# A change to a kernel

A Trainium2 kernel in raw Bass. Each change is traced through the code before it is run; then its result is given, and at the end why.

## The inputs

The reference program's inputs, by name, type and shape:

~~~text
x: float32 [1, 1024, 128]
ctx_1024: float32 [1, 6404, 128]
mask_BxSxS2_bk1: bool [1, 1024, 6404]
L0_xattn_Wq: float32 [128, 128]
L0_xattn_bq: float32 [128]
L0_xattn_Wk: float32 [128, 128]
L0_xattn_bk: float32 [128]
L0_xattn_Wv: float32 [128, 128]
L0_xattn_bv: float32 [128]
L0_xattn_Wo: float32 [128, 128]
L0_xattn_bo: float32 [128]
L0_ffn_gate_w: float32 [8, 128]
L0_ffn_w1: float32 [512, 8, 128]
L0_ffn_b1: float32 [8, 512]
L0_ffn_w2: float32 [128, 8, 512]
L0_ffn_b2: float32 [8, 128]
~~~

## The kernel

This version passes the check below. Parts that the changes do not touch are left out, as marked.

~~~python
import concourse.bass as bass
from concourse import mybir
from contextlib import ExitStack
F32 = mybir.dt.float32
BF16 = mybir.dt.bfloat16
U8 = mybir.dt.uint8
U16 = mybir.dt.uint16
I32 = mybir.dt.int32
ACT = mybir.ActivationFunctionType
ALU = mybir.AluOpType
AX = mybir.AxisListType
P = 128
S, D, H = 1024, 128, 16
HD = D // H
S2 = 6404
E, F = 8, 512
QT = S // P
FT = F // P
T = -(-S2 // P)
PAD = T * P - S2
KW = T * P
SCALE = float(HD) ** -0.5
BIG = 2.0 ** 100
EPS = 1e-5
FOLD_STEPS = 7
GATE_STEPS = 18
COMBOS = [(0, 0), (1, 0), (2, 0), (0, 1), (1, 1), (0, 2), (1, 2)]
NC = 2 * len(COMBOS)
KEY_RUNS = [(8, 3), (32, 2), (48, 2)]
KEY_DMAS = 2 * len(KEY_RUNS)
G = H // 2
CHUNKS = -(-T // 4)
BF16_ONES = 1.0 + 0x3F80 / 2.0 ** 23
BOUND = 40.0
CTX_CUTS = [(1, 12), (12, 24), (24, 36), (36, T)]
def build(nc, x, ctx_in, mask, Wq, bq, Wk, bk, Wv, bv, Wo, bo, gate_w, w1, b1, w2, b2, out):
    with ExitStack() as es:
        def sb(name, shape, dt):
            return es.enter_context(nc.sbuf_tensor(name, shape, dt))
        def sem(name):
            return es.enter_context(nc.semaphore(name))
        kparts_dram = nc.dram_tensor("kparts_dram", (3, P, P), BF16, kind="Internal").ap()
        qparts_dram = nc.dram_tensor("qparts_dram", (3, P, S), BF16, kind="Internal").ap()
# ... lines 44 to 49 left out
        arenaC = sb("arenaC", [P, 1664], F32)
        wT = sb("wT", [P, 4, D], F32)
        wk_turned = sb("wk_turned", [P, D], F32)
        bk_turned = sb("bk_turned", [1, D], F32)
        gateT = sb("gateT", [P, E], F32)
        b1T = sb("b1T", [P, FT, E], F32)
        b2_sb = sb("b2_sb", [E, D], F32)
        w1T = sb("w1T", [P, E, FT, P], F32)
        w2T = sb("w2T", [P, E, FT, D], F32)
        brow = sb("brow", [1, 4, D], F32)
        ones = sb("ones", [P, 512], F32)
        ident = sb("ident", [P, P], F32)
        identb = sb("identb", [P, P], BF16)
        nbig = sb("nbig", [P, P], BF16)
        maskT = sb("maskT", [P, 2, S], BF16)
        stat = sb("stat", [P, 5, QT], F32)
        keys = sb("keys", [P, G, P], BF16)
        keys_in = sb("keys_in", [P, G, P], BF16)
        vcur = sb("vcur", [P, H, 32], F32)
        cnt4 = sb("cnt4", [P, 2, T], F32)
        tcol = sb("tcol", [64, 5], F32)
        headsel = sb("headsel", [P, H], BF16)
        bkcol = sb("bkcol", [P, 1], F32)
        norms = sb("norms", [H, 4], F32)
        bound = sb("bound", [1, 5], F32)
        tri = sb("tri", [64, 64], F32)
        iota_s = sb("iota_s", [64, 64], F32)
        iota_p = sb("iota_p", [64, 1], F32)
        hot = sb("hot", [64, 64], F32)
        plan = sb("plan", [1, 72], I32)
        iota_e = sb("iota_e", [P, QT * E], F32)
        peak = maskT[:, :, :].rearrange("p a q -> p (a q)").bitcast(F32)
        tmax = peak[:, 0:128].rearrange("p (w g t) -> p w g t", g=G, t=QT)
        rmax = peak[:, 768:896].rearrange("p (w g t) -> p w g t", g=G, t=QT)
        mres = peak[:, 128:384].rearrange("p (a k) -> p a k", a=2)
        mparts = peak[:, 384:576].bitcast(BF16).rearrange("p (c k) -> p c k", c=3)
        mpT = peak[:, 576:768].bitcast(BF16).rearrange("p (c k) -> p c k", c=3)
        xn = arenaA[:, 0:1024].rearrange("p (t d) -> p t d", d=D)
        sq = arenaA[:, 1024:2048].rearrange("p (t d) -> p t d", d=D)
# ... lines 89 to 101 left out
        cT = arenaC[:, 512:640]
# ... lines 103 to 107 left out
        kparts = arenaC[:, 1152:1344].bitcast(BF16).rearrange("p (c k) -> p c k", c=3)
        kres = arenaC[:, 640:768].rearrange("p (a k) -> p a k", a=1)
        s2row = arenaC[0:1, 768:896]
        vnext = arenaC[:, 896:1024]
# ... lines 112 to 116 left out
        after = ctx_sb[:, :, :].rearrange("p t d -> p (t d)")
# ... lines 118 to 124 left out
        epi_e = after[0:E, 3072:4096]
        nmax = early[:, 2688:2720].rearrange("p (a h) -> p a h", a=2)
        squares = early[:, 2176:2688].bitcast(BF16).rearrange("p (b k) -> p b k", b=2)
        hT = masks_f32[:, 0:8192].rearrange(
            "p (b t q) -> p b t q", b=2, t=FT)
        maskw = mask_u8[:, :, :].bitcast(I32)
        bank = es.enter_context(nc.psum_tensor("bank", [P, 8, 512], F32))
        maskT_ps = bank[:, 7, :].bitcast(BF16)
        b6 = bank[:, 6, :]
        sizes = bank[:, 4:6, :].rearrange("p a (t h) -> p (a t) h", h=H)
        names = ("x_in w_in row_in gate_in b1_in b2_in w1_in w2_in ctx_in ctxpad pad const ln sqrt xnT_ps xT_sb "
                 "q_ps q_sb qw qr qzero wt_ps wt_sb wtb_ps wtb_sb and_ cs_ps cs_sb pl_ps pl_sb plan_ready m_cb "
                 "m_ct m_ctsb m_kv m_kch m_kw m_kr m_mb m_qk m_red m_max m_fin m_finT m_finsb shift cb ct ctsb kv "
                 "kch kw kr vc mb mt mc vn fold or_ qk ex pv ac u_ps u_dve cq_ps cq_sb at_ps x2s ln2 sqrt2 x2T_ps "
                 "x2T_sb lg gt gtexp gT_ps gT_sb hps hact yps yacc b2ps outs vinit sp_at pool_at dve_at pe_at hs "
                 "qn_ps kn_ps bd bd_ps bd_sqrt bd_row kones sqr cc_ps cc_sb kk_ps wk_sb s2 bias kzero vzero "
                 "kc m_kc").split()
        s = {n: sem(n) for n in names}
        ctx_in_s = [sem(f"ctx_in{k}") for k in range(len(CTX_CUTS))]
        mask_in = [sem(f"mask_in{t}") for t in range(QT)]
        block = es.enter_context(nc.Block())
        @block.sync
        def _(sp):
            sp.dma_start(x_sb[:, :, :], x.rearrange("a (p t) d -> p (a t) d", t=QT)).then_inc(s["x_in"], 16)
            for i, w in enumerate((Wq, Wk, Wv, Wo)):
                sp.dma_start(wraw[:, i, :], w).then_inc(s["w_in"], 16)
            sp.dma_start(bkcol[:, :], bk.rearrange("(n a) -> n a", a=1)).then_inc(s["row_in"], 16)
            for i, b in enumerate((bq, bk, bv, bo)):
                sp.dma_start(brow[0:1, i, :], b.rearrange("(a n) -> a n", a=1)).then_inc(s["row_in"], 16)
            c = ctx_in[0, P - PAD:S2, :].rearrange("(t p) d -> p t d", p=P)
            for k, (t0, t1) in enumerate(CTX_CUTS):
# ... lines 156 to 168 left out
            def key_rows(i, chain, written, read, copied):
                sp.wait_ge(chain, i * 4 + 4)
                sp.dma_start(kparts_dram.rearrange("c p k -> p c k"), kparts[:, :, :]).then_inc(written, 16)
                sp.wait_ge(written, i * 16 + 16)
                sp.sem_inc(s["sp_at"], 1)
                sp.wait_ge(copied, i + 1)
                sp.sem_inc(s["sp_at"], 1)
                for w in range(2):
                    for row, parts in KEY_RUNS:
                        sp.dma_start(keys_in[64 * w + row:64 * w + row + HD * parts, :, :],
                                     kparts_dram.rearrange("c (d g w) k -> w (c d) g k", d=HD, w=2)[w, 0:HD * parts]).then_inc(read, 16)
# ... lines 180 to 203 left out
        def _(pool):
# ... lines 205 to 209 left out
            nc.gpsimd.affine_select(out=ident[:, :], in_=ident[:, :], compare_op=ALU.not_equal, fill=1.0,
                                    base=0, pattern=[[-1, P]], channel_multiplier=1).then_inc(s["const"], 1)
            nc.gpsimd.memset(ones[:, :], 1.0).then_inc(s["const"], 1)
            pool.wait_ge(s["const"], 3)
            nc.gpsimd.tensor_copy(identb[:, :], ident[:, :]).then_inc(s["const"], 1)
# ... lines 215 to 231 left out
            for w in range(2):
                nc.gpsimd.memset(qS[64 * w:64 * w + 8, :, :].bitcast(F32), BF16_ONES).then_inc(s["qzero"], 1)
                nc.gpsimd.memset(keys_in[64 * w:64 * w + 8, :, :].bitcast(F32), 0.0).then_inc(s["kzero"], 1)
                pool.wait_ge(s["qzero"], w + 1)
                pool.wait_ge(s["kzero"], w + 1)
            nc.gpsimd.memset(vcur[:, :, :], 0.0).then_inc(s["vzero"], 1)
            pool.wait_ge(s["vzero"], 1)
            nc.gpsimd.memset(vcur[:, :, HD:HD + 1], 1.0).then_inc(s["vinit"], 1)
            for k in range(len(CTX_CUTS)):
# ... lines 241 to 243 left out
            third = T // 3 * D
            nc.gpsimd.tensor_tensor(fold, cflat[:, 0:third], cflat[:, third:2 * third], ALU.add).then_inc(s["fold"], 1)
            pool.wait_ge(s["fold"], 1)
            nc.gpsimd.tensor_tensor(fold, fold, cflat[:, 2 * third:3 * third], ALU.add).then_inc(s["fold"], 1)
            w, k = T // 3, 2
            while w > 1:
                pool.wait_ge(s["fold"], k)
                if w % 2:
                    nc.gpsimd.tensor_tensor(fold[:, 0:D], fold[:, 0:D], fold[:, (w - 1) * D:w * D], ALU.add).then_inc(s["fold"], 1)
                    w, k = w - 1, k + 1
                    pool.wait_ge(s["fold"], k)
# ... lines 255 to 261 left out
            pool.wait_ge(s["plan_ready"], 1)
            nc.gpsimd.memset(s2row[:, :], float(S2)).then_inc(s["s2"], 1)
            n = pool.value_load(plan[0:1, 64:65], min_val=1, max_val=T)
            def tile_in(i, cb, ct, mb, mask_used, per_tile, first):
                tile = pool.value_load(plan[0:1, bass.ds(i, 1)], min_val=0, max_val=T - 1)
                pool.wait_ge(ct, i + 1)
                nc.gpsimd.tensor_copy(cbuf[:, :], ctx_sb[:, bass.ds(tile, 1), :].rearrange("p a d -> p (a d)")).then_inc(cb, 1)
                if mb is None:
                    return
                pool.wait_ge(mask_used, i * per_tile + first)
                nc.gpsimd.tensor_copy(mbf[:, :, :], mask_u8[:, :, bass.ds(tile * P, P)]).then_inc(mb, 1)
            general = pool.value_load(plan[0:1, 65:66], min_val=0, max_val=1)
            with pool.If(general):
                with pool.Fori(0, n + 1) as i:
                    tile_in(i, s["m_cb"], s["m_ct"], s["m_mb"], s["m_qk"], 16, 17)
                pool.wait_ge(s["m_ct"], n + 2)
                pool.sem_inc(s["pool_at"], 1)
                pool.wait_ge(s["m_mb"], n + 1)
                pool.sem_inc(s["pool_at"], 1)
            with pool.Fori(0, n + 1) as i:
                tile_in(i, s["cb"], s["ct"], None, None, 0, 0)
        def layer_norm(dve, xin, xout, scratch, done, sqrt_done):
            c = [0]
            def step(ins):
                c[0] += 1
                ins.then_inc(done, 1)
                dve.wait_ge(done, c[0])
            mean, var, root, inv, t1 = (stat[:, k, :] for k in range(5))
            step(nc.vector.tensor_reduce(mean, xin, axis=AX.X, op=ALU.add))
            step(nc.vector.tensor_scalar(mean, mean, 1.0 / D, None, ALU.mult))
            step(nc.vector.tensor_tensor(xout, xin, mean.rearrange("p (t a) -> p t a", a=1).broadcast_to([P, QT, D]), ALU.subtract))
            step(nc.vector.tensor_tensor(scratch, xout, xout, ALU.mult))
            step(nc.vector.tensor_reduce(var, scratch, axis=AX.X, op=ALU.add))
            step(nc.vector.tensor_scalar(var, var, 1.0 / D, EPS, ALU.mult, ALU.add))
            dve.wait_ge(sqrt_done, 1)
            step(nc.vector.reciprocal(inv, root))
            step(nc.vector.tensor_tensor(t1, var, inv, ALU.mult))
            step(nc.vector.tensor_tensor(t1, t1, root, ALU.add))
            step(nc.vector.tensor_scalar(t1, t1, 0.5, None, ALU.mult))
            step(nc.vector.reciprocal(inv, t1))
            nc.vector.tensor_tensor(xout, xout, inv.rearrange("p (t a) -> p t a", a=1).broadcast_to([P, QT, D]), ALU.mult).then_inc(done, 1)
        def parts3(dve, dst, src, res, chain, base):
            nc.vector.tensor_copy(dst[0], src).then_inc(chain, 1)
            dve.wait_ge(chain, base + 1)
            nc.vector.tensor_tensor(res[0], src, dst[0], ALU.subtract).then_inc(chain, 1)
            dve.wait_ge(chain, base + 2)
            nc.vector.tensor_copy(dst[1], res[0]).then_inc(chain, 1)
            dve.wait_ge(chain, base + 3)
            nc.vector.tensor_tensor(dst[2], res[0], dst[1], ALU.subtract).then_inc(chain, 1)
        @block.vector
        def _(dve):
# ... lines 313 to 350 left out
            nc.vector.tensor_reduce(cnt4[:, 0, :], ab, axis=AX.X, op=ALU.add)
            nc.vector.tensor_reduce(cnt4[:, 1, :], ob, axis=AX.X, op=ALU.add).then_inc(s["pl_sb"], 1)
            dve.wait_ge(s["kn_ps"], CHUNKS)
            nc.vector.tensor_reduce(nmax[:, 0, :], sizes[:, T:T + QT, :].rearrange("p t h -> p h t"), axis=AX.X, op=ALU.max).then_inc(s["bd"], 1)
            nc.vector.tensor_reduce(nmax[:, 1, :], sizes[:, 0:T, :].rearrange("p t h -> p h t"), axis=AX.X, op=ALU.max).then_inc(s["bd"], 1)
            dve.wait_ge(s["pl_ps"], 1)
            nc.vector.tensor_scalar(tcol[0:T, 0:1], b6[0:T, 0:1], 255.0 * 4 * P - 0.5, None, ALU.is_lt)
            nc.vector.tensor_scalar(tcol[0:T, 1:2], b6[0:T, 1:2], 0.5, None, ALU.is_lt).then_inc(s["pl_sb"], 1)
            dve.wait_ge(s["pl_sb"], 2)
            nc.vector.tensor_tensor(tcol[0:T, 2:3], tcol[0:T, 0:1], tcol[0:T, 1:2], ALU.subtract).then_inc(s["pl_sb"], 1)
            dve.wait_ge(s["bd_ps"], 1)
            nc.vector.tensor_reduce(norms[:, 0:2], bank[0:H, 2, 0:2 * P].rearrange("p (a k) -> p a k", a=2), axis=AX.X, op=ALU.max).then_inc(s["bd"], 1)
            dve.wait_ge(s["bd"], 3)
            nc.vector.tensor_tensor(norms[:, 2:3], norms[:, 0:1], norms[:, 1:2], ALU.mult).then_inc(s["bd"], 1)
            dve.wait_ge(s["pl_ps"], 2)
            nc.vector.tensor_tensor(tcol[0:T, 3:4], b6[0:T, 4:5], tcol[0:T, 1:2], ALU.mult).then_inc(s["pl_sb"], 1)
            dve.wait_ge(s["pl_sb"], 4)
            nc.vector.scalar_tensor_tensor(tcol[0:T, 4:5], b6[0:T, 3:4], tcol[0:T, 2:3], tcol[0:T, 3:4], ALU.mult, ALU.add).then_inc(s["pl_sb"], 1)
            dve.wait_ge(s["pl_sb"], 5)
            nc.vector.tensor_scalar(hot[0:T, :], iota_s[0:T, :], tcol[0:T, 4:5], tcol[0:T, 0:1], ALU.is_equal, ALU.mult).then_inc(s["pl_sb"], 1)
            dve.wait_ge(s["bd_ps"], 2)
            nc.vector.tensor_reduce(bound[:, 0:1], bank[0:1, 4, 0:H], axis=AX.X, op=ALU.max).then_inc(s["bd"], 1)
            dve.wait_ge(s["pl_ps"], 3)
            nc.vector.tensor_copy(plan[0:1, 0:64], b6[0:1, 64:128])
            nc.vector.tensor_scalar(bound[:, 4:5], b6[0:1, 128:129], 0.5, None, ALU.is_lt).then_inc(s["pl_sb"], 1)
            dve.wait_ge(s["pl_sb"], 7)
            nc.vector.tensor_tensor(plan[0:1, 66:67], b6[0:1, 129:130], bound[:, 4:5], ALU.add)
            nc.vector.tensor_scalar(plan[0:1, 64:65], b6[0:1, 128:129], 1.0, None, ALU.max).then_inc(s["pl_sb"], 1)
            dve.wait_ge(s["bd_sqrt"], 1)
            nc.vector.tensor_scalar(bound[:, 2:3], bound[:, 1:2], BOUND / SCALE, None, ALU.is_le).then_inc(s["bd"], 1)
            dve.wait_ge(s["bd"], 6)
            nc.vector.tensor_scalar(plan[0:1, 65:66], bound[:, 2:3], -1.0, 1.0, ALU.mult, ALU.add).then_inc(s["bd"], 1)
            nc.vector.scalar_tensor_tensor(bound[:, 3:4], bound[:, 1:2], -1.0, bound[:, 2:3], ALU.mult, ALU.mult).then_inc(s["plan_ready"], 1)
            dve.wait_ge(s["plan_ready"], 1)
            dve.wait_ge(s["bd_row"], 1)
            dve.wait_ge(s["kzero"], 2)
            nc.vector.tensor_copy(keys_in[0:1, :, :].rearrange("p g k -> p (g k)"), bank[0:1, 4, 64:65].broadcast_to([1, G * P])).then_inc(s["bias"], 1)
            n = dve.value_load(plan[0:1, 64:65], min_val=1, max_val=T)
            def turned(i, ct, ctsb):
                dve.wait_ge(ct, i + 2)
                nc.vector.tensor_copy(cT[:, :], b6[:, 0:P]).then_inc(ctsb, 1)
            def key_parts(i, kv, kch):
                dve.wait_ge(kv, i + 1)
                parts3(dve, [kparts[:, k, :] for k in range(3)], b6[:, P:2 * P], [kres[:, 0, :]], kch, i * 4)
            def key_copy(i, read, copied):
                dve.wait_ge(read, i * 16 * KEY_DMAS + 16 * KEY_DMAS)
                nc.vector.tensor_copy(keys[:, :, :].bitcast(F32), keys_in[:, :, :].bitcast(F32)).then_inc(copied, 1)
            general = dve.value_load(plan[0:1, 65:66], min_val=0, max_val=1)
            with dve.If(general):
                nc.vector.memset(rmax[:, :, :, :], -4.0 * BIG).then_inc(s["m_max"], 1)
                dve.sem_inc(s["m_kc"], 1)
                dve.sem_inc(s["m_red"], 2)
                def key_parts_max(i):
                    turned(i, s["m_ct"], s["m_ctsb"])
                    key_parts(i, s["m_kv"], s["m_kch"])
                key_parts_max(0)
                dve.wait_ge(s["bias"], 2)
                key_copy(0, s["m_kr"], s["m_kc"])
                with dve.Fori(0, n) as i:
                    for u in range(16):
                        t, hh = u // 2, u % 2
# ... lines 412 to 425 left out
                dve.wait_ge(s["m_fin"], 1)
                parts3(dve, [mparts[:, k, :] for k in range(3)], mres[:, 0, :], [mres[:, 1, :]], s["m_fin"], 1)
                dve.wait_ge(s["m_finT"], 1)
                nc.vector.tensor_copy(mpT[:, :, :], bank[:, 0, 0:192].bitcast(BF16).rearrange("p (c q) -> p c q", c=3)).then_inc(s["m_finsb"], 1)
                dve.wait_ge(s["m_kc"], n + 2)
                dve.wait_ge(s["shift"], 96)
                nc.vector.memset(keys_in[0:3, :, :], 1.0)
                nc.vector.memset(keys_in[64:67, :, :], 1.0).then_inc(s["kones"], 1)
                dve.wait_ge(s["kones"], 1)
                dve.wait_ge(s["m_kw"], n * 16 + 16)
                dve.sem_inc(s["dve_at"], 1)
                dve.wait_ge(s["m_mb"], n + 1)
                dve.sem_inc(s["dve_at"], 1)
            def parts(i):
                key_parts(i, s["kv"], s["kch"])
                nc.vector.tensor_copy(vnext[:, :], b6[:, 2 * P:3 * P]).then_inc(s["vn"], 1)
            def mask_in_bf16(i):
                tile = dve.value_load(plan[0:1, bass.ds(i, 1)], min_val=0, max_val=T - 1)
                dve.wait_ge(s["mt"], i + 1)
                nc.vector.tensor_copy(mbf[:, :, :], mask_u8[:, :, bass.ds(tile * P, P)]).then_inc(s["mb"], 1)
            def mask_copy(i):
                dve.wait_ge(s["mt"], i + 2)
                nc.vector.tensor_copy(maskT[:, bass.ds(i % 2, 1), :], maskT_ps.rearrange("p (a q) -> p a q", a=1)).then_inc(s["mc"], 1)
            def value_copy():
                nc.vector.tensor_copy(vcur[:, :, 0:HD], vnext[:, :].rearrange("p (h d) -> p h d", d=HD)).then_inc(s["vc"], 1)
            def add(i, k):
                dve.wait_ge(s["pv"], i * 8 + k + 5)
                dve.wait_ge(s["ac"], i * 8 + k + 2)
                a = accU[:, k // 2, 512 * (k % 2):512 * (k % 2) + 512]
                nc.vector.tensor_tensor(a, bank[:, 4 + k % 2, :], a, ALU.add).then_inc(s["ac"], 1)
            dve.sem_inc(s["ac"], 1)
            mask_in_bf16(0)
            turned(0, s["ct"], s["ctsb"])
            parts(0)
            dve.wait_ge(s["vinit"], 1)
            dve.wait_ge(s["vn"], 1)
            value_copy()
            mask_copy(0)
            dve.sem_inc(s["kc"], 1)
            dve.wait_ge(s["bias"], 2)
            key_copy(0, s["kr"], s["kc"])
            def tile_sums(i, masks):
                for k in range(8):
                    if k == 0 and masks:
                        mask_in_bf16(i + 1)
                    if k == 1:
                        turned(i + 1, s["ct"], s["ctsb"])
                    if k == 2:
                        dve.wait_ge(s["kw"], i * 16 + 16)
                        parts(i + 1)
                    if k == 7:
                        dve.wait_ge(s["qk"], i * 16 + 33)
                        key_copy(i + 1, s["kr"], s["kc"])
                    if k >= 1:
                        add(i, k - 1)
                    if k == 5 and masks:
                        mask_copy(i + 1)
                add(i, 7)
                dve.wait_ge(s["vn"], i + 2)
                value_copy()
            partial = dve.value_load(plan[0:1, 66:67], min_val=0, max_val=T)
            with dve.If(partial):
                with dve.Fori(0, partial) as i:
                    tile_sums(i, True)
            with dve.If(n - partial):
                with dve.Fori(partial, n) as i:
                    tile_sums(i, False)
            dve.wait_ge(s["ac"], n * 8 + 2)
            dve.sem_inc(s["dve_at"], 1)
# ... lines 495 to 500 left out
            for hf in range(2):
                dve.wait_ge(s["u_ps"], hf + 1)
                U = bank[:, 4 * hf:4 * hf + 4, :].rearrange("p t (k c) -> p (t k) c", c=32)
# ... lines 504 to 508 left out
                if hf:
                    dve.wait_ge(s["u_dve"], 5)
                nc.vector.tensor_scalar(flag, U[:, :, HD], 0.0, None, ALU.is_equal).then_inc(s["u_dve"], 1)
                dve.wait_ge(s["u_dve"], c0 + 1)
                nc.vector.scalar_tensor_tensor(weight, flag, float(S2), U[:, :, HD], ALU.mult, ALU.add).then_inc(s["u_dve"], 1)
                for t in range(4):
                    last = nc.vector.tensor_tensor(tmp[:, H * t:H * t + H, :], over(flag)[:, H * t:H * t + H, :],
# ... lines 516 to 525 left out
            dve.wait_ge(s["at_ps"], 1)
            nc.vector.tensor_tensor(x2, x_sb[:, :, :], bank[:, 2:4, :].rearrange("p a (t d) -> p (a t) d", d=D), ALU.add).then_inc(s["x2s"], 1)
            dve.wait_ge(s["x2s"], 1)
            layer_norm(dve, x2, xn2, sq2, s["ln2"], s["sqrt2"])
# ... lines 530 to 533 left out
            def step(ins):
                c[0] += 1
                ins.then_inc(s["gt"], 1)
                dve.wait_ge(s["gt"], c[0])
# ... lines 538 to 564 left out
            dve.wait_ge(s["b2ps"], 1)
            nc.vector.tensor_tensor(x2, x2, bank[:, 2:4, :].rearrange("p a (t d) -> p (a t) d", d=D), ALU.add).then_inc(s["yacc"], 1)
            for e in range(E):
                for t in range(QT):
                    dve.wait_ge(s["yps"], e * QT + t + 1)
                    dve.wait_ge(s["yacc"], max(1, (e - 1) * QT + t + 2))
                    last = nc.vector.scalar_tensor_tensor(x2[:, t, :], bank[:, 6 + t % 2, 0:P], ge[9][:, t, e:e + 1], x2[:, t, :],
                                                          ALU.mult, ALU.add).then_inc(s["yacc"], 1)
        @block.scalar
        def _(act):
            act.wait_ge(s["ln"], 6)
            nc.scalar.activation(stat[:, 2, :], stat[:, 1, :], ACT.Sqrt).then_inc(s["sqrt"], 1)
            act.wait_ge(s["wt_ps"], 1)
            nc.scalar.activation(wT[:, :, :], bank[:, 4, :].rearrange("p (a b) -> p a b", a=4), ACT.Copy).then_inc(s["wt_sb"], 1)
            act.wait_ge(s["wt_ps"], 2)
            nc.scalar.activation(gateT[:, :], bank[:, 5, 0:E], ACT.Copy).then_inc(s["wt_sb"], 1)
            nc.scalar.activation(b1T[:, :, :], bank[:, 5, 64:64 + FT * E].rearrange("p (a e) -> p a e", a=FT), ACT.Copy).then_inc(s["wt_sb"], 1)
            act.wait_ge(s["wt_sb"], 1)
            nc.scalar.activation(wk_turned[:, :].rearrange("p (d h) -> p h d", h=H), wT[:, 1, :].rearrange("p (h d) -> p h d", d=HD), ACT.Copy).then_inc(s["wk_sb"], 1)
            act.wait_ge(s["row_in"], 80)
            nc.scalar.activation(bk_turned[:, :].rearrange("p (d h) -> p h d", h=H), brow[0:1, 1, :].rearrange("p (h d) -> p h d", d=HD), ACT.Copy).then_inc(s["wk_sb"], 1)
            act.wait_ge(s["q_sb"], 2)
            act.wait_ge(s["row_in"], 80)
            for k in range(2):
                nc.scalar.activation(squares[:, k, :], bank[:, 2 + k, :], ACT.Square).then_inc(s["sqr"], 1)
            for c in range(CHUNKS + 1):
                if c < CHUNKS:
                    w = min(512, KW - 512 * c)
                    act.wait_ge(s["cc_ps"], c + 1)
                    nc.scalar.activation(ctx_cT[:, c % 2, 0:w], bank[:, c % 2, 0:w], ACT.Copy).then_inc(s["cc_sb"], 1)
                if c >= 1:
                    w = min(512, KW - 512 * (c - 1))
                    act.wait_ge(s["kk_ps"], c)
                    if c < 3:
                        act.wait_ge(s["qn_ps"], 1)
                    else:
                        act.wait_ge(s["kn_ps"], c - 2)
                    nc.scalar.activation(squares[:, (c - 1) % 2, 0:w], bank[:, 6 + (c - 1) % 2, 0:w], ACT.Square, bias=bkcol[:, :]).then_inc(s["sqr"], 1)
            act.wait_ge(s["bd"], 5)
            nc.scalar.activation(bound[:, 1:2], bound[:, 0:1], ACT.Sqrt, scale=1.02).then_inc(s["bd_sqrt"], 1)
            act.wait_ge(s["plan_ready"], 1)
            n = act.value_load(plan[0:1, 64:65], min_val=1, max_val=T)
            act.wait_ge(s["bd_row"], 1)
            act.wait_ge(s["kzero"], 2)
            nc.scalar.activation(keys_in[64:65, :, :].rearrange("p g k -> p (g k)"), bank[64:65, 4, 64:65].broadcast_to([1, G * P]), ACT.Copy).then_inc(s["bias"], 1)
            nc.scalar.preload_act_table(ACT.Exp)
            act.sem_inc(s["ex"], 2)
# ... lines 612 to 626 left out
            for e in range(E):
                for k in range(2 * FT):
# ... lines 629 to 632 left out
                    nc.scalar.activation(hT[:, e % 2, k // 2, 512 * (k % 2):512 * (k % 2) + 512], bank[:, 4 + c % 2, :],
                                         ACT.Gelu_apprx_tanh, bias=b1T[:, k // 2, e:e + 1]).then_inc(s["hact"], 1)
        @block.tensor
        def _(pe):
# ... lines 637 to 662 left out
            for k in range(2):
                pe.wait_ge(s["sqr"], k + 1)
                for t in range(4):
                    last = mm(sizes[:, T + 4 * k + t, :], squares[:, k, t * P:(t + 1) * P], headsel[:, :], start=True, stop=True)
            last.then_inc(s["qn_ps"], 1)
            pe.wait_ge(s["q_sb"], 4)
            pe.wait_ge(s["ctx_in"], 16)
            cuts = {t0: k for k, (t0, _) in enumerate(CTX_CUTS)}
            for c in range(CHUNKS + 2):
                if c < CHUNKS:
                    tiles = range(4 * c, min(4 * c + 4, T))
                    if c >= 2:
                        pe.wait_ge(s["cc_sb"], c - 1)
                    for t in tiles:
                        if t in cuts:
                            pe.wait_ge(ctx_in_s[cuts[t]], 16)
                        last = nc.tensor.transpose(bank[:, c % 2, (t - 4 * c) * P:(t - 4 * c + 1) * P], ctx_sb[:, t, :], ident[:, :])
                    last.then_inc(s["cc_ps"], 1)
                if 1 <= c <= CHUNKS:
                    w = min(512, KW - 512 * (c - 1))
                    pe.wait_ge(s["cc_sb"], c)
                    if c >= 3:
                        pe.wait_ge(s["sqr"], c)
                    mm(bank[:, 6 + (c - 1) % 2, 0:w], wT[:, 1, :], ctx_cT[:, (c - 1) % 2, 0:w], start=True, stop=True).then_inc(s["kk_ps"], 1)
                if c >= 2:
                    w = min(512, KW - 512 * (c - 2))
                    pe.wait_ge(s["sqr"], c + 1)
                    for t in range(w // P):
                        last = mm(sizes[:, 4 * (c - 2) + t, :], squares[:, (c - 2) % 2, t * P:(t + 1) * P], headsel[:, :], start=True, stop=True)
                    last.then_inc(s["kn_ps"], 1)
            pe.wait_ge(s["sqr"], CHUNKS + 2)
            pe.wait_ge(s["pl_sb"], 1)
            mm(b6[0:T, 0:1], cnt4[:, 0, :], ones[:, 0:1], start=True, stop=True)
            mm(b6[0:T, 1:2], cnt4[:, 1, :], ones[:, 0:1], start=True, stop=True).then_inc(s["pl_ps"], 1)
            pe.wait_ge(s["bd"], 2)
            nc.tensor.transpose(bank[0:H, 2, 0:P], nmax[:, 0, :], ident[:, :])
            nc.tensor.transpose(bank[0:H, 2, P:2 * P], nmax[:, 1, :], ident[:, :]).then_inc(s["bd_ps"], 1)
            pe.wait_ge(s["pl_sb"], 3)
            mm(b6[0:T, 3:4], tri[0:T, 0:T], tcol[0:T, 2:3], start=True, stop=True)
            mm(b6[0:T, 4:5], tri[0:T, 0:T], tcol[0:T, 1:2], start=True, stop=False)
            mm(b6[0:T, 4:5], ones[0:T, 0:T], tcol[0:T, 2:3], start=False, stop=True).then_inc(s["pl_ps"], 1)
            pe.wait_ge(s["bd"], 4)
            mm(bank[0:1, 4, 0:H], norms[:, 2:3], ident[0:H, 0:H], start=True, stop=True).then_inc(s["bd_ps"], 1)
            pe.wait_ge(s["pl_sb"], 6)
            mm(b6[0:1, 64:128], iota_p[0:T, :], hot[0:T, :], start=True, stop=True)
            mm(b6[0:1, 128:129], tcol[0:T, 0:1], ones[0:T, 0:1], start=True, stop=True)
            mm(b6[0:1, 129:130], tcol[0:T, 2:3], ones[0:T, 0:1], start=True, stop=True).then_inc(s["pl_ps"], 1)
            pe.wait_ge(s["plan_ready"], 1)
            mm(bank[:, 4, 64:65], ones[0:1, 0:P], bound[0:1, 3:4], start=True, stop=True).then_inc(s["bd_row"], 1)
            pe.wait_ge(s["pl_sb"], 8)
            n = pe.value_load(plan[0:1, 64:65], min_val=1, max_val=T)
            def turn(i, cb, ct):
                pe.wait_ge(cb, i + 1)
                nc.tensor.transpose(b6[:, 0:P], cbuf[:, :], ident[:, :]).then_inc(ct, 1)
            def project(i, ctsb, kv, values):
                pe.wait_ge(ctsb, i + 1)
                mm(b6[:, P:2 * P], wk_turned[:, :], cT[:, :], start=True, stop=False)
                last = mm(b6[:, P:2 * P], bk_turned[:, :], ones[0:1, 0:P], start=False, stop=True)
                if values:
                    mm(b6[:, 2 * P:3 * P], cT[:, :], wT[:, 2, :], start=True, stop=False)
                    last = mm(b6[:, 2 * P:3 * P], ones[0:1, 0:P], brow[0:1, 2, :], start=False, stop=True)
                last.then_inc(kv, 1)
            pe.wait_ge(s["wk_sb"], 2)
            pe.wait_ge(s["qr"], 16 * NC)
            pe.wait_ge(s["qzero"], 2)
            general = pe.value_load(plan[0:1, 65:66], min_val=0, max_val=1)
            with pe.If(general):
                pe.sem_inc(s["m_ct"], 1)
                pe.sem_inc(s["m_qk"], 16)
                pe.sem_inc(s["m_qk"], 1)
                turn(0, s["m_cb"], s["m_ct"])
                project(0, s["m_ctsb"], s["m_kv"], False)
                with pe.Fori(0, n) as i:
                    pe.wait_ge(s["m_kc"], i + 2)
                    pe.wait_ge(s["m_mb"], i + 1)
                    for u in range(16):
                        t, hh = u // 2, u % 2
                        pe.wait_ge(s["m_red"], i * 16 + u + 1)
                        for a in range(2):
                            o = bank[:, 2 * hh + a, :]
                            mm(o, nbig[:, :], mbf[:, t, :].rearrange("p (a k) -> p a k", a=1).broadcast_to([P, 4, P]), start=True, stop=False)
                            for b in range(4):
                                pair, rows = 4 * hh + b, slice(64 * a, 64 * a + 64)
                                last = mm(o[:, b * P:(b + 1) * P], qS[rows, pair, t * P:(t + 1) * P], keys[rows, pair, :], start=False, stop=(b == 3), tile_position=(64 * a, 0))
                        last.then_inc(s["m_qk"], 1)
                        if u == 3:
# ... lines 749 to 757 left out
                pe.wait_ge(s["shift"], 96)
                pe.wait_ge(s["kones"], 1)
                pe.sem_inc(s["pe_at"], 1)
            pe.sem_inc(s["ct"], 1)
# ... lines 762 to 765 left out
            def scores(i, u, ui, tile, hides):
                pe.wait_ge(s["ex"], i * 16 + ui + 1)
                kk = u // 2
                g, cols = 2 * (kk // 2) + u % 2, slice(512 * (kk % 2), 512 * (kk % 2) + 512)
                if hides:
                    for a in range(2):
                        mm(bank[:, 2 * (u % 2) + a, :], nbig[:, :], maskT[:, bass.ds(tile % 2, 1), cols].rearrange("p a q -> p (a q)"), start=True, stop=False)
                for a in range(2):
                    rows = slice(64 * a, 64 * a + 64)
                    last = mm(bank[:, 2 * (u % 2) + a, :], keys[rows, g, :], qS[rows, g, cols], start=not hides, stop=True, tile_position=(64 * a, 0))
                last.then_inc(s["qk"], 1)
            def values(i, k):
                pe.wait_ge(s["ex"], i * 16 + 2 * k + 4)
                pe.wait_ge(s["ac"], i * 8 + k + 1)
                if k == 0:
                    pe.wait_ge(s["vc"], i + 1)
                for j in range(4):
                    q = 512 * (j % 2)
                    last = mm(bank[32 * j:32 * j + 32, 4 + k % 2, :], vcur[:, 4 * (k // 2) + j, :],
                              probs[(2 * k + j // 2) % 8][:, q:q + 512], start=True, stop=True, tile_position=(0, 32 * j))
                last.then_inc(s["pv"], 1)
            def mask_turn(i):
                pe.wait_ge(s["mb"], i + 1)
                for t in range(QT):
                    last = nc.tensor.transpose(maskT_ps[:, t * P:(t + 1) * P], mbf[:, t, :], identb[:, :])
                last.then_inc(s["mt"], 1)
            turn(0, s["cb"], s["ct"])
            project(0, s["ctsb"], s["kv"], True)
            mask_turn(0)
            pe.wait_ge(s["kc"], 2)
            pe.wait_ge(s["mc"], 1)
            scores(0, 0, 0, 0, True)
            scores(0, 1, 1, 0, True)
            def tile_steps(i, hides):
                for k in range(8):
                    if k == 7:
                        pe.wait_ge(s["kc"], i + 3)
                        if hides:
                            pe.wait_ge(s["mc"], i + 2)
                    scores(i, (2 * k + 2) % 16, 2 * k + 2, i + (k == 7), hides)
                    scores(i, (2 * k + 3) % 16, 2 * k + 3, i + (k == 7), hides)
                    values(i, k)
                    if k == 0:
                        pe.wait_ge(s["vn"], i + 1)
                        turn(i + 1, s["cb"], s["ct"])
                    if k == 1:
                        project(i + 1, s["ctsb"], s["kv"], True)
                    if k == 3 and hides:
                        mask_turn(i + 1)
            partial = pe.value_load(plan[0:1, 66:67], min_val=0, max_val=T)
            with pe.If(partial):
                with pe.Fori(0, partial) as i:
                    tile_steps(i, True)
            with pe.If(n - partial):
                with pe.Fori(partial, n) as i:
                    tile_steps(i, False)
            def sums_turn(half):
                for t in range(4 * half, 4 * half + 4):
                    for gg in range(4):
                        last = nc.tensor.transpose(bank[:, t, gg * P:(gg + 1) * P], accU[:, gg, t * P:(t + 1) * P], ident[:, :])
                last.then_inc(s["u_ps"], 1)
            pe.wait_ge(s["ac"], n * 8 + 2)
            pe.wait_ge(s["vc"], n + 1)
            sums_turn(0)
            pe.wait_ge(s["fold"], FOLD_STEPS)
            pe.wait_ge(s["s2"], 1)
            mm(b6[:, 200:201], csum[:, :], ones[:, 0:1], start=True, stop=True).then_inc(s["cs_ps"], 1)
            pe.wait_ge(s["cs_sb"], 1)
            mm(b6[0:1, 256:384], csT[:, :], wT[:, 2, :], start=True, stop=True).then_inc(s["cs_ps"], 1)
            pe.wait_ge(s["cs_sb"], 2)
            mm(b6[:, 384:512], ones[0:1, 0:P], vsrow[0:1, :], start=True, stop=False)
            mm(b6[:, 384:512], s2row[0:1, :], brow[0:1, 2, :], start=False, stop=True).then_inc(s["cs_ps"], 1)
            pe.wait_ge(s["cs_sb"], 3)
            sums_turn(1)
            def expert_weights(k0, k1):
                pe.wait_ge(s["w1_in" if k0 < E else "w2_in"], 16)
                for k in range(k0, k1):
                    if k >= 2:
                        pe.wait_ge(s["wtb_sb"], k - 1)
                    for a in range(FT):
                        src = w1raw[:, a, k, :] if k < E else w2raw[:, k - E, a * P:(a + 1) * P]
                        last = nc.tensor.transpose(bank[:, (2 if k < E else 6) + k % 2, a * P:(a + 1) * P], src, ident[:, :])
                    last.then_inc(s["wtb_ps"], 1)
# ... lines 849 to 872 left out
            def up(e):
                for k in range(2 * FT):
                    c = e * 2 * FT + k
                    if c >= 2:
                        pe.wait_ge(s["hact"], c - 1)
                    mm(bank[:, 4 + c % 2, :], w1T[:, e, k // 2, :], x2T[:, 512 * (k % 2):512 * (k % 2) + 512],
                       start=True, stop=True).then_inc(s["hps"], 1)
            def down(e):
                pe.wait_ge(s["hact"], (e + 1) * 2 * FT)
                for t in range(QT):
                    c = e * QT + t
                    if c >= 2:
                        pe.wait_ge(s["yacc"], c)
                    for a in range(FT):
                        last = mm(bank[:, 6 + t % 2, 0:P], hT[:, e % 2, a, t * P:(t + 1) * P], w2T[:, e, a, :],
                                  start=(a == 0), stop=(a == FT - 1))
                    last.then_inc(s["yps"], 1)
# ... lines 890 to 904 left out
_INS = ['x', 'ctx_1024', 'mask_BxSxS2_bk1', 'L0_xattn_Wq', 'L0_xattn_bq', 'L0_xattn_Wk', 'L0_xattn_bk', 'L0_xattn_Wv',
        'L0_xattn_bv', 'L0_xattn_Wo', 'L0_xattn_bo', 'L0_ffn_gate_w', 'L0_ffn_w1', 'L0_ffn_b1', 'L0_ffn_w2', 'L0_ffn_b2']
def kernel(**inputs):
# ... lines 908 to 913 left out
    for name in _INS:
        a = _np.ascontiguousarray(inputs[name])
        arrays[f"in_{name}_dram"] = a
        args.append(nc.dram_tensor(f"in_{name}_dram", a.shape, _mybir.dt.from_np(a.dtype), kind="ExternalInput").ap())
    args.append(nc.dram_tensor("out_0_dram", (1, S, D), F32, kind="ExternalOutput").ap())
# ... lines 919 to 922 left out
~~~

## The check

Each version is built for the chip and then run in the instruction-level simulator with its race detector on. The run must end, and the outputs must be finite and agree with the reference within bounds. A version can fail by a data race, a semaphore race, a deadlock, NaN or inf, wrong values, a read of memory that it has not written, or a refusal by the build. The simulator fills memory that was never written with NaN and refuses most reads of bytes that still belong to an earlier tile. The race detector takes semaphore waits and drains, with what follows from them, as order. Queue order serves between TensorE's matmuls and transposes, except in the row-tile case below; on another engine it does not order a compute instruction's write after an earlier compute instruction's read, whatever the distance. It also counts as data races, when nothing orders them, two engines on one PSUM bank and 32-partition quadrant, reads included; two matmuls from different row tiles of one tiling mode into one bank and quadrant; and two Pool instructions in which different Q7 cores both read or both write the same 16 partitions, the cores being counted from each operand's start partition. A wait on an engine's compute instruction covers its earlier compute instructions. Most reads of SBUF or PSUM bytes last written under another tensor's name are refused, padding included.

## Change 1, to the kernel above

~~~diff
--- before.py
+++ after.py
@@ -70,6 +70,8 @@
         tcol = sb("tcol", [64, 5], F32)
         headsel = sb("headsel", [P, H], BF16)
         bkcol = sb("bkcol", [P, 1], F32)
+        bk_col = sb("bk_col", [P, 1], F32)
+        bv_all = sb("bv_all", [P, D], F32)
         norms = sb("norms", [H, 4], F32)
         bound = sb("bound", [1, 5], F32)
         tri = sb("tri", [64, 64], F32)
@@ -137,7 +139,7 @@
                  "m_ct m_ctsb m_kv m_kch m_kw m_kr m_mb m_qk m_red m_max m_fin m_finT m_finsb shift cb ct ctsb kv "
                  "kch kw kr vc mb mt mc vn fold or_ qk ex pv ac u_ps u_dve cq_ps cq_sb at_ps x2s ln2 sqrt2 x2T_ps "
                  "x2T_sb lg gt gtexp gT_ps gT_sb hps hact yps yacc b2ps outs vinit sp_at pool_at dve_at pe_at hs "
-                 "qn_ps kn_ps bd bd_ps bd_sqrt bd_row kones sqr cc_ps cc_sb kk_ps wk_sb s2 bias kzero vzero "
+                 "qn_ps kn_ps bd bd_ps bd_sqrt bd_row kones sqr cc_ps cc_sb kk_ps wk_sb s2 bias kzero vzero kb_ps kb_sb "
                  "kc m_kc").split()
         s = {n: sem(n) for n in names}
         ctx_in_s = [sem(f"ctx_in{k}") for k in range(len(CTX_CUTS))]
@@ -278,7 +280,7 @@
                 pool.sem_inc(s["pool_at"], 1)
                 pool.wait_ge(s["m_mb"], n + 1)
                 pool.sem_inc(s["pool_at"], 1)
-            with pool.Fori(0, n + 1) as i:
+            with pool.Fori(0, n + 2) as i:
                 tile_in(i, s["cb"], s["ct"], None, None, 0, 0)
         def layer_norm(dve, xin, xout, scratch, done, sqrt_done):
             c = [0]
@@ -385,13 +387,24 @@
             dve.wait_ge(s["bd_row"], 1)
             dve.wait_ge(s["kzero"], 2)
             nc.vector.tensor_copy(keys_in[0:1, :, :].rearrange("p g k -> p (g k)"), bank[0:1, 4, 64:65].broadcast_to([1, G * P])).then_inc(s["bias"], 1)
+            dve.wait_ge(s["kb_ps"], 1)
+            nc.vector.tensor_copy(bk_col[:, :], bank[:, 3, 0:1])
+            nc.vector.tensor_copy(bv_all[:, :], bank[:, 3, P:2 * P]).then_inc(s["kb_sb"], 1)
+            dve.wait_ge(s["kb_sb"], 1)
             n = dve.value_load(plan[0:1, 64:65], min_val=1, max_val=T)
             def turned(i, ct, ctsb):
                 dve.wait_ge(ct, i + 2)
                 nc.vector.tensor_copy(cT[:, :], b6[:, 0:P]).then_inc(ctsb, 1)
             def key_parts(i, kv, kch):
                 dve.wait_ge(kv, i + 1)
-                parts3(dve, [kparts[:, k, :] for k in range(3)], b6[:, P:2 * P], [kres[:, 0, :]], kch, i * 4)
+                kt = b6[:, P:2 * P]
+                nc.vector.tensor_scalar(kparts[:, 0, :], kt, bk_col[:, :], None, ALU.add).then_inc(kch, 1)
+                dve.wait_ge(kch, i * 4 + 1)
+                nc.vector.scalar_tensor_tensor(kres[:, 0, :], kt, bk_col[:, :], kparts[:, 0, :], ALU.add, ALU.subtract).then_inc(kch, 1)
+                dve.wait_ge(kch, i * 4 + 2)
+                nc.vector.tensor_copy(kparts[:, 1, :], kres[:, 0, :]).then_inc(kch, 1)
+                dve.wait_ge(kch, i * 4 + 3)
+                nc.vector.tensor_tensor(kparts[:, 2, :], kres[:, 0, :], kparts[:, 1, :], ALU.subtract).then_inc(kch, 1)
             def key_copy(i, read, copied):
                 dve.wait_ge(read, i * 16 * KEY_DMAS + 16 * KEY_DMAS)
                 nc.vector.tensor_copy(keys[:, :, :].bitcast(F32), keys_in[:, :, :].bitcast(F32)).then_inc(copied, 1)
@@ -438,7 +451,7 @@
                 dve.sem_inc(s["dve_at"], 1)
             def parts(i):
                 key_parts(i, s["kv"], s["kch"])
-                nc.vector.tensor_copy(vnext[:, :], b6[:, 2 * P:3 * P]).then_inc(s["vn"], 1)
+                nc.vector.tensor_tensor(vnext[:, :], b6[:, 2 * P:3 * P], bv_all[:, :], ALU.add).then_inc(s["vn"], 1)
             def mask_in_bf16(i):
                 tile = dve.value_load(plan[0:1, bass.ds(i, 1)], min_val=0, max_val=T - 1)
                 dve.wait_ge(s["mt"], i + 1)
@@ -457,6 +470,7 @@
             mask_in_bf16(0)
             turned(0, s["ct"], s["ctsb"])
             parts(0)
+            turned(1, s["ct"], s["ctsb"])
             dve.wait_ge(s["vinit"], 1)
             dve.wait_ge(s["vn"], 1)
             value_copy()
@@ -466,14 +480,13 @@
             key_copy(0, s["kr"], s["kc"])
             def tile_sums(i, masks):
                 for k in range(8):
-                    if k == 0 and masks:
-                        mask_in_bf16(i + 1)
-                    if k == 1:
-                        turned(i + 1, s["ct"], s["ctsb"])
-                    if k == 2:
+                    if k == 0:
                         dve.wait_ge(s["kw"], i * 16 + 16)
                         parts(i + 1)
+                    if k == 1 and masks:
+                        mask_in_bf16(i + 1)
                     if k == 7:
+                        turned(i + 2, s["ct"], s["ctsb"])
                         dve.wait_ge(s["qk"], i * 16 + 33)
                         key_copy(i + 1, s["kr"], s["kc"])
                     if k >= 1:
@@ -707,6 +720,9 @@
             mm(b6[0:1, 64:128], iota_p[0:T, :], hot[0:T, :], start=True, stop=True)
             mm(b6[0:1, 128:129], tcol[0:T, 0:1], ones[0:T, 0:1], start=True, stop=True)
             mm(b6[0:1, 129:130], tcol[0:T, 2:3], ones[0:T, 0:1], start=True, stop=True).then_inc(s["pl_ps"], 1)
+            pe.wait_ge(s["wk_sb"], 2)
+            mm(bank[:, 3, 0:1], bk_turned[:, :], ones[0:1, 0:1], start=True, stop=True)
+            mm(bank[:, 3, P:2 * P], ones[0:1, 0:P], brow[0:1, 2, :], start=True, stop=True).then_inc(s["kb_ps"], 1)
             pe.wait_ge(s["plan_ready"], 1)
             mm(bank[:, 4, 64:65], ones[0:1, 0:P], bound[0:1, 3:4], start=True, stop=True).then_inc(s["bd_row"], 1)
             pe.wait_ge(s["pl_sb"], 8)
@@ -716,13 +732,10 @@
                 nc.tensor.transpose(b6[:, 0:P], cbuf[:, :], ident[:, :]).then_inc(ct, 1)
             def project(i, ctsb, kv, values):
                 pe.wait_ge(ctsb, i + 1)
-                mm(b6[:, P:2 * P], wk_turned[:, :], cT[:, :], start=True, stop=False)
-                last = mm(b6[:, P:2 * P], bk_turned[:, :], ones[0:1, 0:P], start=False, stop=True)
+                last = mm(b6[:, P:2 * P], wk_turned[:, :], cT[:, :], start=True, stop=True)
                 if values:
-                    mm(b6[:, 2 * P:3 * P], cT[:, :], wT[:, 2, :], start=True, stop=False)
-                    last = mm(b6[:, 2 * P:3 * P], ones[0:1, 0:P], brow[0:1, 2, :], start=False, stop=True)
+                    last = mm(b6[:, 2 * P:3 * P], cT[:, :], wT[:, 2, :], start=True, stop=True)
                 last.then_inc(kv, 1)
-            pe.wait_ge(s["wk_sb"], 2)
             pe.wait_ge(s["qr"], 16 * NC)
             pe.wait_ge(s["qzero"], 2)
             general = pe.value_load(plan[0:1, 65:66], min_val=0, max_val=1)
@@ -791,12 +804,15 @@
                 last.then_inc(s["mt"], 1)
             turn(0, s["cb"], s["ct"])
             project(0, s["ctsb"], s["kv"], True)
+            pe.wait_ge(s["vn"], 1)
+            turn(1, s["cb"], s["ct"])
             mask_turn(0)
             pe.wait_ge(s["kc"], 2)
             pe.wait_ge(s["mc"], 1)
             scores(0, 0, 0, 0, True)
             scores(0, 1, 1, 0, True)
             def tile_steps(i, hides):
+                project(i + 1, s["ctsb"], s["kv"], True)
                 for k in range(8):
                     if k == 7:
                         pe.wait_ge(s["kc"], i + 3)
@@ -805,11 +821,9 @@
                     scores(i, (2 * k + 2) % 16, 2 * k + 2, i + (k == 7), hides)
                     scores(i, (2 * k + 3) % 16, 2 * k + 3, i + (k == 7), hides)
                     values(i, k)
-                    if k == 0:
-                        pe.wait_ge(s["vn"], i + 1)
-                        turn(i + 1, s["cb"], s["ct"])
-                    if k == 1:
-                        project(i + 1, s["ctsb"], s["kv"], True)
+                    if k == 6:
+                        pe.wait_ge(s["vn"], i + 2)
+                        turn(i + 2, s["cb"], s["ct"])
                     if k == 3 and hides:
                         mask_turn(i + 1)
             partial = pe.value_load(plan[0:1, 66:67], min_val=0, max_val=T)
~~~

### Trace

1. Hunks in order.
- a. New SBUF tensors `bk_col` [128,1] and `bv_all` [128,128], fp32.
- b. New semaphores `kb_ps`, `kb_sb`.
- c. Pool main loop runs `n + 2` trips; touches `plan`, `cbuf`, `ct`, `cb`.
- d. DVE copies bank 3 columns 0 and 128:256 into `bk_col`, `bv_all`; `key_parts` adds the bias itself, on `kch`.
- e. `vnext` becomes `b6[:, 256:384] + bv_all`.
- f. `turned(1)` added to the DVE prologue.
- g. `tile_sums`: `parts(i+1)` at k=0, `mask_in_bf16` at k=1, `turned(i+2)` at k=7.
- h. PE writes bank 3 after `wk_sb` ≥ 2, increments `kb_ps`.
- i. `project` loses the bias matmuls; the `wk_sb` wait moves up.
- j. PE prologue gains `vn` ≥ 1 and `turn(1)`; `project(i+1)` heads `tile_steps`.
- k. `turn(i+2)` at k=6 after `vn` ≥ i+2.

2. Bank 3 (d, h). Does the PE write collide with ACT's earlier `Square` read of `bank[:, 2 + k, :]`? `pe.wait_ge(s["sqr"], CHUNKS + 2)` comes before it and closes that. `bk_turned` is written under `wk_sb` ≥ 2. `brow` is covered because ACT waits `row_in` ≥ 80 before the second `wk_sb` increment. Both matmuls are complete groups, so the second `start=True` clears only bits; the data in column 0 stays. DVE reads after `kb_ps` ≥ 1. The next PE writes to bank 3 are scores or max-pass matmuls, after `ctsb` or `m_ctsb` ≥ 1. That increment comes from a DVE instruction later than the two copies, so they are covered. `kb_sb` ≥ 1 sits on the second copy and covers the first before `bk_col` serves as a pointer scalar.

3. Values and legality (d, e). `bk_turned` [1,128] as the stationary operand against `ones[0:1,0:1]` gives a [128,1] column. This is the per-partition term that the old matmul added to Kᵀ. `bv_all` is bv on every row, as before. Each new DVE instruction has one PSUM input, an SBUF output and start partition 0. `kch` still rises by 4 per call, with waits at 4i+1, 4i+2 and 4i+3.

4. Pool loop (c). The index i reaches n+1 ≤ 52, inside `plan[0:64]`, all of which DVE writes. Slots beyond the used ones come from `hot` columns that are zero unless matched, which yields a valid tile number. Pool trip j needs `ct` ≥ j+1. `ct` is 1 from `sem_inc`, plus one for each of turns 0..n+1, so it ends at n+3. Trip n+1 needs n+2, which turn n gives. The last `turn(n+1)` needs `cb` ≥ n+2, which trip n+1 gives. The counts meet.

5. Bank 6, prologue. `turn(1)` writes `b6[:, 0:P]` after `vn` ≥ 1, the last DVE read in `parts(0)`. `turned(1)` waits `ct` ≥ 3, which is `turn(1)`. It overwrites `cT`, read by `project(0)`; `parts(0)` waited `kv` ≥ 1, so that read has finished. `project(1)` waits `ctsb` ≥ 2, which is `turned(1)`, so DVE has left the bank.

6. Bank 6, loop. In trip i, `project(i+1)` needs `ctsb` ≥ i+2, from `turned(i+1)`. `parts(i+1)` needs `kv` ≥ i+2 and raises `vn` to i+2. `turn(i+2)` at PE k=6 needs `vn` ≥ i+2. `turned(i+2)` at DVE k=7 needs `ct` ≥ i+4, which is `turn(i+2)`. For i=0 these are 2, 2, 2, 4; for i=5 they are 7, 7, 7, 9. The chain alternates PE and DVE strictly. After the loop, PE writes `b6[:, 200:201]` after `ac` ≥ 8n+2, from `add(n-1, 7)`, which follows `turned(n+1)` on DVE and covers it.

7. Cycles. DVE k=7 blocks on `turn(i+2)` before `add(i,6)`. PE reaches that turn after `values(i,6)`, which needs `ac` ≥ 8i+7. `add(i,k)` waits `ac` ≥ 8i+k+2 and so raises it to 8i+k+3 (the final 8n+2 agrees). 8i+7 comes from `add(i,4)` at DVE k=5, which precedes k=7. `mask_turn(i+1)` at PE k=3 needs `mb` ≥ i+2, given at DVE k=1. `parts(i+1)` needs `project(i+1)`, which depends only on the previous trip. No cycle forms.

8. `vnext`, same engine, write after read. `value_copy()` reads `vnext` as the last instruction of trip i (for i=0 in the prologue). Does a wait order it before `parts(i+1)` rewrites `vnext`, now at k=0?
- Old code: the write came at k=2, after `add(i,0)` waited on `pv`; `values(i,0)` had waited `vc` ≥ i+1. That chain is now after the write.
- New code, waits before the write: `kw`, `kv` ≥ i+2, and `kch` ≥ 4(i+1)+1, +2, +3.
- The `kch` waits are on DVE instructions issued after `value_copy`. A wait on an engine's compute instruction covers its earlier compute instructions, so `dve.wait_ge(kch, i * 4 + 1)` already covers the read.
The write to `vnext` follows that wait, which closes the suspicion.

9. `kparts` and `kres`. The first write of `parts(i+1)` is `kparts[:, 0, :]`, read by the DMA of `key_rows(i)`. `kw` ≥ 16i+16 orders it. Earlier DVE reads of `kparts[:,0]` by `parts(i)` precede `kch` ≥ 4i+4, which SP waits on before that DMA, so `kw` covers them too. `kres` is written after `kch` ≥ base+1. In the max pass the first two instructions keep the same read and write sets as before, apart from `bk_col`; its loop body is partly left out.

10. `cT` in the loop. `turned(i+2)` overwrites `cT`, read by `project(i+1)`. Its wait `ct` ≥ i+4 is on a later PE instruction, and `kv` ≥ i+2 was also passed at k=0. `cbuf` keeps the `ct`/`cb` handshake of step 4.

11. `mbf` and bank 7. `mask_in_bf16(i+1)` keeps `mt` ≥ i+2; the lines before the PE prologue that preset `mt`, `qk` and `pv` are left out. `mask_turn(i+1)` rewrites bank 7 after `mb` ≥ i+2, whose instruction follows `mask_copy(i)` on DVE, so that read is covered.

12. Semaphore waits on DMAs. `dve.wait_ge(kw, 16i+16)` precedes `parts(i+1)`, and the next `kw` DMA needs `kch` from `parts(i+1)`, so one DMA alone meets the wait. The number of `parts` calls is still n+1, so SP's trip count is unaffected.

13. `project(i+1)` beside `scores` on PE. It is a full-array matmul into bank 6, which no row-tiled matmul writes. `vcur` keeps its order: `value_copy` follows `add(i,7)`, which waited on `pv` for `values(i,7)`.

14. Weighing. No step led to a race, a cycle or a wrong value. The riskiest new access is the early write of `vnext` in `parts(i+1)` after `value_copy`, closed by `dve.wait_ge(kch, i * 4 + 1)`. Next is bank 6, closed by `pe.wait_ge(s["vn"], i + 2)`. The growth of about 0.5 KiB per partition is small and the total cannot be formed. The forecast is a pass.

Verdict before the run: it passes the check (chance of passing: 77 in 100).

### Result

The version passed the check. It also gave the right result on a Trainium2 chip.

## Why change 1 passed

A near version failed with a data race:

~~~text
PsumBankConflict: PSUM bank conflict (core 0): DVE READ(bank) and the earlier PE WRITE(bank) both use PSUM bank 6, partitions 0-31, and nothing orders them: the earlier instruction is PE instruction #157 and engine DVE is only synchronized with PE instructions through #155.
Prior Instruction I-1876 :  PE Matmult out=[dt.float32@bank_set+3456:[[4096, 128], [1, 128]]] in=[dt.float32@brow_set+256:[[512, 1], [1, 128]], dt.float32@ones_set:[[512, 1], [1, 128]]] start_tensor_calc=True stop_tensor_calc=True tile_size=(32, 128) tile_position=(0, 0)  update:S[kb_ps]++1
[cut]
~~~

From that version to this one:

~~~diff
--- before.py
+++ after.py
@@ -389,6 +389,6 @@
             nc.vector.tensor_copy(keys_in[0:1, :, :].rearrange("p g k -> p (g k)"), bank[0:1, 4, 64:65].broadcast_to([1, G * P])).then_inc(s["bias"], 1)
             dve.wait_ge(s["kb_ps"], 1)
-            nc.vector.tensor_copy(bk_col[:, :], b6[:, 256:257])
-            nc.vector.tensor_copy(bv_all[:, :], b6[:, 384:512]).then_inc(s["kb_sb"], 1)
+            nc.vector.tensor_copy(bk_col[:, :], bank[:, 3, 0:1])
+            nc.vector.tensor_copy(bv_all[:, :], bank[:, 3, P:2 * P]).then_inc(s["kb_sb"], 1)
             dve.wait_ge(s["kb_sb"], 1)
             n = dve.value_load(plan[0:1, 64:65], min_val=1, max_val=T)
@@ -722,6 +722,6 @@
             mm(b6[0:1, 129:130], tcol[0:T, 2:3], ones[0:T, 0:1], start=True, stop=True).then_inc(s["pl_ps"], 1)
             pe.wait_ge(s["wk_sb"], 2)
-            mm(b6[:, 256:257], bk_turned[:, :], ones[0:1, 0:1], start=True, stop=True)
-            mm(b6[:, 384:512], ones[0:1, 0:P], brow[0:1, 2, :], start=True, stop=True).then_inc(s["kb_ps"], 1)
+            mm(bank[:, 3, 0:1], bk_turned[:, :], ones[0:1, 0:1], start=True, stop=True)
+            mm(bank[:, 3, P:2 * P], ones[0:1, 0:P], brow[0:1, 2, :], start=True, stop=True).then_inc(s["kb_ps"], 1)
             pe.wait_ge(s["plan_ready"], 1)
             mm(bank[:, 4, 64:65], ones[0:1, 0:P], bound[0:1, 3:4], start=True, stop=True).then_inc(s["bd_row"], 1)
@@ -805,4 +805,5 @@
             turn(0, s["cb"], s["ct"])
             project(0, s["ctsb"], s["kv"], True)
+            pe.wait_ge(s["vn"], 1)
             turn(1, s["cb"], s["ct"])
             mask_turn(0)
@@ -812,5 +813,4 @@
             scores(0, 1, 1, 0, True)
             def tile_steps(i, hides):
-                pe.wait_ge(s["vn"], i + 1)
                 project(i + 1, s["ctsb"], s["kv"], True)
                 for k in range(8):
@@ -823,4 +823,5 @@
                     values(i, k)
                     if k == 6:
+                        pe.wait_ge(s["vn"], i + 2)
                         turn(i + 2, s["cb"], s["ct"])
                     if k == 3 and hides:
~~~

The weakest place is the PSUM bank given to the two new bias matmuls. TensorE issues them right after the third `pl_ps` increment, behind only `pe.wait_ge(s["wk_sb"], 2)`. That same increment releases VectorE's plan reads of bank 6.

The near version wrote `b6[:, 256:257]` and `b6[:, 384:512]`. The message names I-1876, the `kb_ps` matmul, at offset 3456 = 6·512 + 384. VectorE was synchronized only through #155, two instructions earlier, likely the third `pl_ps` matmul. The read is likely one after `dve.wait_ge(s["pl_ps"], 3)`, such as `tensor_copy(plan[0:1, 0:64], b6[0:1, 64:128])`. The columns are disjoint, but the bank and quadrant are the same.

The message gives the rule: two engines on one bank and 32-partition quadrant need an order. The Trainium skill, "PSUM — Partial Sum Buffer", agrees. It reports the collision on trn2 even at disjoint columns. No chip run of the near version is shown.

The passing version writes `bank[:, 3, 0:1]` and `bank[:, 3, P:2 * P]`. ScalarE's earlier `Square` read of bank 3 is ordered by `pe.wait_ge(s["sqr"], CHUNKS + 2)`. VectorE's two new copies read bank 3 only after `dve.wait_ge(s["kb_ps"], 1)`. Later score writes there follow the `ctsb` or `m_ctsb` wait in `project`, which covers both copies. The diff also moves the `vn` waits to stand before `turn(1)` and `turn(i + 2)`. The first of them orders `turn(1)` after the bank 6 reads of `parts(0)`. The message does not report that pair, and both waits come after I-1876 on TensorE, so they play no part in the reported fault.

The trace in hindsight. The forecast was right. Step 2 decided it, though step 14 ranked `vnext` as riskier.

- Step 3, "Each new DVE instruction has one PSUM input": the writes of `kparts[:, 1, :]` and `kparts[:, 2, :]` have none.
- Step 8, "last instruction of trip i": the read before `parts(i+1)` ends trip i−1. The closing `kch` wait still holds.
- Step 13, "no row-tiled matmul writes" bank 6: true inside the loop only. The one-row `vsrow` matmul writes it later, likely as the message's (32, 128) tile.

Steps 4, 7, 9, 11 and 12 rested partly on left-out lines: `hot`'s inputs, the presets of `ac`, `pv` and `mt`, and the `key_rows` calls. The pass settles these, and the SBUF growth, for the inputs run.

To carry over. When a change adds a matmul into spare columns of a PSUM bank, list every other engine's access to that bank and quadrant around its issue point, and find the wait that orders each one. Disjoint columns give no protection.
